# A change to a kernel

A Trainium2 kernel in Tile for eight cores. Each change is traced through the code before it is run; then its result is given, and at the end why.

## The inputs

From the reference program:

~~~python
kernel_name = 'mk_adj_preln_d2_adj_r2_c40eba'
_drawn_inputs = setup_float32
def setup_float32(seed: int=0):
    np.random.seed(seed)
    _w = jnp.asarray
    def _rec_inputs():
        import jax
        import jax.numpy as jnp
        _gk = jax.random.key(0)
        x = -0.0002037 + 1 * jax.random.normal(jax.random.fold_in(_gk, 1), (5000, 128), jnp.float32)
        _a = jax.random.bernoulli(jax.random.fold_in(_gk, 2), 0.0032, (5000, 5000))
        _af = _a.astype(jnp.float32)
        adj = _af
        return (x, adj)
    x, adj = _rec_inputs()
    def _L0_gnn_setup():
        import jax, jax.numpy as jnp
        import numpy as np
        N = 5000
        F = 128
        C = 16
        AL = 0.1
        EPS = 1e-12
        key = jax.random.key(0)
        k1, k2, k3, k4 = jax.random.split(key, 4)
        A = (jax.random.uniform(k1, (N, N)) > 0.99).astype(jnp.float32)
        x = jax.random.normal(k2, (N, F), dtype=jnp.float32)
        h0 = jax.random.normal(k3, (N, F), dtype=jnp.float32)
        labels = jax.random.randint(k4, (N,), 0, C)
        y = jax.nn.one_hot(labels, C, dtype=jnp.float32)
        return {'input': x, 'A': A, 'h0': h0, 'y': y}
    _L0_gnn_all = _L0_gnn_setup()
    _L0_gnn_in = {k: v for k, v in _L0_gnn_all.items() if k in ('h0', 'y')}
    del _L0_gnn_all
    def _L1_gnn_setup():
        import jax, jax.numpy as jnp
        import numpy as np
        N = 4096
        D = 128
        ALPHA = 0.2
        NEG_INF = -9000000000000000.0
        key = jax.random.key(0)
        k1, k2, k3, k4, k5, k6 = jax.random.split(key, 6)
        inputs = jax.random.normal(k1, (N, D), dtype=jnp.float32)
        adj = (jax.random.uniform(k2, (N, N)) < 32.0 / N).astype(jnp.float32)
        adj = jnp.maximum(adj, jnp.eye(N, dtype=jnp.float32))
        cmt_weight = jax.random.uniform(k3, (N, 1), dtype=jnp.float32)
        W = jax.random.normal(k4, (D, D), dtype=jnp.float32) * (1.0 / np.sqrt(D))
        a1 = jax.random.normal(k5, (D, 1), dtype=jnp.float32) * 0.1
        a2 = jax.random.normal(k6, (D, 1), dtype=jnp.float32) * 0.1
        return {'inputs': inputs, 'adj': adj, 'cmt_weight': cmt_weight, 'W': W, 'a1': a1, 'a2': a2}
    _L1_gnn_all = _L1_gnn_setup()
    _L1_gnn_in = {k: v for k, v in _L1_gnn_all.items() if k in ('cmt_weight', 'W', 'a1', 'a2')}
    del _L1_gnn_all
    return {'x': x, 'adj': adj, 'L0_gnn_h0': _L0_gnn_in['h0'], 'L0_gnn_y': _L0_gnn_in['y'], 'L1_gnn_cmt_weight': _L1_gnn_in['cmt_weight'], 'L1_gnn_W': _L1_gnn_in['W'], 'L1_gnn_a1': _L1_gnn_in['a1'], 'L1_gnn_a2': _L1_gnn_in['a2']}
def setup_float32(seed=0):
    import zlib
    import numpy as np
    out = dict(_drawn_inputs(seed))
    spreads = {}
    factors = {'L1_gnn_a1': 3.676}
    for name, (base, spread) in spreads.items():
        noise = np.random.default_rng([zlib.crc32(name.encode()), seed]).standard_normal(out[name].shape)
        drawn = base * np.exp(spread * noise) if base else spread * noise
        out[name] = jnp.asarray(drawn.astype(out[name].dtype))
    for name, factor in factors.items():
        out[name] = (out[name] * factor).astype(out[name].dtype)
    return out
def setup_inputs():
    return {k: jnp.asarray(v).astype(jnp.bfloat16) for k, v in setup_float32(0).items()}
~~~

## The kernel

This version passes the check below.

~~~python
from contextlib import ExitStack
import concourse.bass as bass
from concourse import mybir
from concourse.masks import make_identity
AF = mybir.ActivationFunctionType
ALU = mybir.AluOpType
BF = mybir.dt.bfloat16
F32 = mybir.dt.float32
U16 = mybir.dt.uint16
ET = mybir.EngineType
N, D, C = 5000, 128, 16
NT, NB, P = 40, 5, 128
NR = 8
TAIL = N - P
DUP = NT * P - N
PW = 136
HW_ = PW // 2
F0 = 40.0
EPS = 1e-5
TINY = 1e-30
RW = 64
E1 = 3
def input_shard_spec():
    return {}
def kernel(tc, ins, outs):
    nc = tc.nc
    V, S, G, T = nc.vector, nc.scalar, nc.gpsimd, nc.tensor
    x, adj, h0, y = ins["x"], ins["adj"], ins["L0_gnn_h0"], ins["L0_gnn_y"]
    W, a1, a2 = ins["L1_gnn_W"], ins["L1_gnn_a1"], ins["L1_gnn_a2"]
    out = outs[0]
    pid = nc.partition_id()
    base4 = nc.s_assert_within(pid * 640 + 4 * P - (pid // 7) * DUP, 0, TAIL,
                               skip_runtime_bounds_check_because="4480 + 512 - 120 is the largest value, at pid 7")
    def row0(b):
        return pid * 640 + b * P if b < 4 else base4
    with (
        tc.sbuf_pool(name="cst", bufs=1) as cst,
        tc.sbuf_pool(name="big", bufs=1) as big,
        tc.sbuf_pool(name="rot", bufs=2) as rot,
        tc.sbuf_pool(name="sml", bufs=2) as sml,
        tc.tile_pool(name="drm", bufs=1, space=bass.MemoryType.DRAM) as drm,
        tc.psum_pool(name="pst", bufs=1) as pst,
        ExitStack() as late,
    ):
        xs = big.tile([P, NB, D], BF, name="xs")
        hown = cst.tile([P, NB, D], BF, name="hown")
        at = big.tile([P, NB, NT, P], BF, name="at")
        h = big.tile([P, NT, D], BF, name="h")
        attn = cst.tile([P, NB, P], BF, name="attn")
        yt = cst.tile([P, NT, 32], BF, name="yt")
        wn = cst.tile([P, D], BF, name="wn")
        av = cst.tile([P, 2], BF, name="av")
        h0s = cst.tile([P, NB, D], BF, name="h0s")
        V.memset(yt[:], 0.0)
        nc.sync.dma_start(out=xs[:, 0:4, :], in_=x[bass.ds(row0(0), 4 * P), :].rearrange("(b p) f -> p b f", p=P))
        nc.sync.dma_start(out=xs[:, 4, :], in_=x[bass.ds(row0(4), P), :])
        nc.scalar.dma_start(out=yt[:, 0:NT - 1, 0:C], in_=y[0:(NT - 1) * P, :].rearrange("(t p) c -> p t c", p=P))
        nc.scalar.dma_start(out=yt[:, NT - 1, 0:C], in_=y[TAIL:N, :])
        G.dma_start(out=wn[:], in_=W[:, :])
        G.dma_start(out=av[:, 0:1], in_=a2[:, :])
        G.dma_start(out=av[:, 1:2], in_=a1[:, :])
        S.preload_act_table_set("natural_log_exp_and_others")
        def load_at(b, lo, hi):
            nc.sync.dma_start_transpose(out=at[:, b, lo:hi, :], in_=adj[bass.ds(row0(b), P), lo * P:hi * P])
        load_at(0, 0, NT - 1)
        nc.sync.dma_start(out=attn[:, 0:4, :], in_=adj[bass.ds(row0(0), 4 * P), TAIL:N].rearrange("(b p) f -> p b f", p=P))
        nc.sync.dma_start(out=attn[:, 4, :], in_=adj[bass.ds(row0(4), P), TAIL:N])
        nc.sync.dma_start(out=h0s[:, 0:4, :], in_=h0[bass.ds(row0(0), 4 * P), :].rearrange("(b p) f -> p b f", p=P))
        nc.sync.dma_start(out=h0s[:, 4, :], in_=h0[bass.ds(row0(4), P), :])
        ident = cst.tile([P, P], BF, name="ident")
        make_identity(nc, ident[:])
        idtiny = cst.tile([P, P], BF, name="idtiny")
        V.tensor_scalar(out=idtiny[:], in0=ident[:], scalar1=TINY, scalar2=None, op0=ALU.mult)
        onesb = cst.tile([P, P], BF, name="onesb")
        V.memset(onesb[:], 1.0)
        epst = cst.tile([P, 1], F32, name="epst")
        V.memset(epst[:], EPS)
        val = cst.tile([P, NT], BF, name="val")
        V.memset(val[:], 1.0)
        V.memset(val[0:DUP, NT - 1:NT], 0.0)
        vlast = cst.tile([P, RW], BF, name="vlast")
        V.memset(vlast[:], 1.0)
        V.memset(vlast[0:DUP, :], 0.0)
        vown = cst.tile([P, NB], F32, name="vown")
        V.tensor_copy(out=vown[:], in_=val[:, bass.ds(pid * NB, NB)])
        y4 = cst.tile([P, 10, P], BF, name="y4")
        own4 = cst.tile([P, NB, P], BF, name="own4")
        wcat = cst.tile([P, D + 2], BF, name="wcat")
        xh = cst.tile([P, NB, D], F32, name="xh")
        x1 = cst.tile([P, NB, D], F32, name="x1")
        x1p = cst.tile([P, NB, D], F32, name="x1p")
        x1d = drm.tile([NB * P, D], F32, name="x1d")
        payf = [cst.tile([P, n, HW_], F32, name=f"payf{k}") for k, n in enumerate((E1, NB - E1))]
        every = [big.tile([P, NR, n, HW_], F32, name=f"every{k}") for k, n in enumerate((E1, NB - E1))]
        for t in payf:
            V.memset(t[:], 0.0)
        rrow = cst.tile([P, NB, P], BF, name="rrow")
        fin = [cst.tile([P, n, D], BF, name=f"fin{k}") for k, n in enumerate((3, 2))]
        gath = [big.tile([P, NR, n, D], BF, name=f"gath{k}") for k, n in enumerate((3, 2))]
        with tc.psum_pool(name="psA", bufs=1) as psA, tc.psum_pool(name="psS", bufs=1) as psS:
            def y_prep():
                for q0, q1 in ((0, 8), (8, 10)):
                    tp = pst.tile([P, 8, P], BF, name="tp")
                    for q in range(q0, q1):
                        T.transpose(tp[:, q - q0, :], yt[:, 4 * q:4 * q + 4, :].rearrange("p a c -> p (a c)"), ident[:])
                    S.activation(out=y4[:, q0:q1, :], in_=tp[:, 0:q1 - q0, :], func=AF.Copy)
                yown = cst.tile([P, NB, 4, 32], BF, name="yown")
                V.tensor_copy(out=yown[:], in_=yt[:, bass.ds(pid * NB, NB), None, :].to_broadcast([P, NB, 4, 32]))
                tp = pst.tile([P, 8, P], BF, name="tp")
                for b in range(NB):
                    T.transpose(tp[:, b, :], yown[:, b, :, :].rearrange("p a c -> p (a c)"), ident[:])
                S.activation(out=own4[:], in_=tp[:, 0:NB, :], func=AF.Copy)
            def w_prep():
                tp = pst.tile([P, 8, P], BF, name="tp")
                T.transpose(tp[:, 0, :], wn[:], ident[:])
                wt = cst.tile([P, P], BF, name="wt")
                V.tensor_copy(out=wt[:], in_=tp[:, 0, :])
                tpf = pst.tile([P, 2], F32, name="tp")
                T.matmul(tpf[:], lhsT=wt[:], rhs=av[:], start=True, stop=True)
                V.tensor_copy(out=wcat[:, 0:D], in_=wn[:])
                V.tensor_copy(out=wcat[:, D:D + 2], in_=tpf[:])
            def tail_prep():
                tp = pst.tile([P, 8, P], BF, name="tp")
                for b in range(NB):
                    T.transpose(tp[:, b, :], attn[:, b, :], ident[:])
                V.tensor_copy(out=at[:, :, NT - 1, :], in_=tp[:, 0:NB, :])
            def warm(n):
                wm = psA.tile([P, D], F32, name="acc", bufs=2)
                for _ in range(n):
                    T.matmul(wm[:], lhsT=ident[:], rhs=onesb[:], start=True, stop=True)
            def ln_own():
                st = sml.tile([P, NB, 6], F32, name="st")
                for t in range(NB):
                    V.bn_stats(out=st[:, t, :], in_=xs[:, t, :])
                mv = sml.tile([P, 4, NB], F32, name="mv")
                s, d, m2, _ = (mv[:, k, :] for k in range(4))
                V.tensor_tensor(out=d, in0=st[:, :, 1], in1=st[:, :, 4], op=ALU.subtract)
                V.tensor_tensor(out=m2, in0=st[:, :, 2], in1=st[:, :, 5], op=ALU.add)
                V.tensor_tensor(out=s, in0=st[:, :, 1], in1=st[:, :, 4], op=ALU.add)
                V.tensor_tensor(out=d, in0=d, in1=d, op=ALU.mult)
                V.scalar_tensor_tensor(out=m2, in0=d, scalar=32.0, in1=m2, op0=ALU.mult, op1=ALU.add)
                rs = sml.tile([P, NB], F32, name="rs")
                S.activation(out=rs[:], in_=m2, func=AF.Ln, scale=1.0 / D, bias=epst[:])
                S.activation(out=rs[:], in_=rs[:], func=AF.Exp, scale=-0.5)
                V.tensor_tensor(out=rs[:], in0=rs[:], in1=vown[:], op=ALU.mult)
                nmr = sml.tile([P, NB], F32, name="nmr")
                V.scalar_tensor_tensor(out=nmr[:], in0=s, scalar=-0.5, in1=rs[:], op0=ALU.mult, op1=ALU.mult)
                for t in range(NB):
                    if t < 3:
                        V.tensor_scalar(out=hown[:, t, :], in0=xs[:, t, :], scalar1=rs[:, t:t + 1],
                                        scalar2=nmr[:, t:t + 1], op0=ALU.mult, op1=ALU.add)
                    else:
                        S.activation(out=hown[:, t, :], in_=xs[:, t, :], func=AF.Relu,
                                     scale=rs[:, t:t + 1], bias=nmr[:, t:t + 1])
                V.tensor_scalar(out=hown[:, 0:3, :], in0=hown[:, 0:3, :], scalar1=0.0, scalar2=None, op0=ALU.max)
            LAG = 4
            THIRDS = ((0, 3, 8), (3, 6, 20), (6, 10, 35))
            tiles = {}
            rsums = psA.tile([P, 8, RW], F32, name="rsums")
            def scores(b, t, mid=lambda: None):
                q0, q1, _ = THIRDS[t]
                ss = rot.tile([P, 16, P], BF, name="ss", bufs=LAG + 3)
                ab = rot.tile([P, 16, P], BF, name="ab", bufs=LAG + 2)
                tiles[b, t] = ss, ab
                sp = [psS.tile([P, 4, P], F32, name=f"sp{g}") for g in range(4)]
                def half(gs):
                    for q in range(q0, q1):
                        for g in gs:
                            T.matmul(sp[g][:, q - q0, :], lhsT=y4[32 * g:32 * g + 32, q, :],
                                     rhs=own4[32 * g:32 * g + 32, b, :], start=True, stop=True,
                                     tile_position=(32 * g, 0))
                    for g in gs:
                        S.activation(out=ss[:, g:4 * (q1 - q0):4, :], in_=sp[g][:, 0:q1 - q0, :], func=AF.Copy)
                half((0, 1))
                mid()
                half((2, 3))
            def mult(b, t):
                q0, q1, p0 = THIRDS[t]
                ss, ab = tiles[b, t]
                n, k = 4 * (q1 - q0), p0 - 4 * q0
                G.tensor_tensor(out=ss[:, k:n, :], in0=ss[:, k:n, :], in1=at[:, b, p0:4 * q1, :], op=ALU.mult)
                V.tensor_tensor(out=ss[:, 0:k, :], in0=ss[:, 0:k, :], in1=at[:, b, 4 * q0:p0, :], op=ALU.mult)
            def absol(b, t, part):
                q0, q1, p0 = THIRDS[t]
                ss, ab = tiles[b, t]
                n, k = 4 * (q1 - q0), p0 - 4 * q0
                lo, hi = ((0, k), (k, n))[part]
                V.tensor_scalar(out=ab[:, lo:hi, :].bitcast(U16), in0=ss[:, lo:hi, :].bitcast(U16),
                                scalar1=0x7FFF, scalar2=None, op0=ALU.bitwise_and)
            def prod(b, t):
                q0, q1, _ = THIRDS[t]
                ss, ab = tiles[b, t]
                if t == 0:
                    tiles[b] = psA.tile([P, D], F32, name="acc", bufs=2), rsums[:, b, :]
                for j in range(4 * q0, 4 * q1):
                    T.matmul(tiles[b][0][:], lhsT=ss[:, j - 4 * q0, :], rhs=h[:, j, :], start=(j == 0), stop=(j == NT - 1))
            def rowsum(b, t):
                q0, q1, _ = THIRDS[t]
                ss, ab = tiles[b, t]
                for j in range(4 * q0, 4 * q1):
                    T.matmul(tiles[b][1], lhsT=ab[:, j - 4 * q0, :], rhs=vlast[:] if j == NT - 1 else onesb[:, 0:RW], start=(j == 0), stop=(j == NT - 1))
            def chain(b):
                acc, rsum = tiles[b]
                ri = sml.tile([P, 1], F32, name="ri")
                st = sml.tile([P, 6], F32, name="st2")
                mv = sml.tile([P, 2], F32, name="mv2")
                rs = sml.tile([P, 1], F32, name="rs2")
                nmr = sml.tile([P, 1], F32, name="nmr2")
                h2 = sml.tile([P, D], BF, name="h2")
                h2t = sml.tile([P, P], BF, name="h2t")
                f1 = sml.tile([P, 1], F32, name="f1")
                dg = sml.tile([P, P], BF, name="dg")
                pk, bb = (0, b) if b < E1 else (1, b - E1)
                pay = payf[pk][:].bitcast(BF)
                pf = payf[pk][:, bb, D // 2 + 1:D // 2 + 4]
                held = {}
                def s0():
                    V.tensor_scalar(out=ri[:], in0=rsum[:, 0:1], scalar1=1e-12, scalar2=1.0 / 0.9, op0=ALU.max, op1=ALU.mult)
                def s1():
                    V.reciprocal(out=ri[:], in_=ri[:])
                def s2():
                    V.scalar_tensor_tensor(out=x1[:, b, :], in0=acc[:], scalar=ri[:], in1=xh[:, b, :],
                                           op0=ALU.mult, op1=ALU.add)
                    nc.sync.dma_start(out=x1d[b * P:(b + 1) * P, :], in_=x1[:, b, :])
                def s3():
                    V.bn_stats(out=st[:], in_=x1[:, b, :])
                def s4():
                    V.bn_aggr(out=mv[:], in_=st[:])
                def s4a():
                    S.activation(out=rs[:], in_=mv[:, 1:2], func=AF.Ln, bias=epst[:])
                    S.activation(out=rs[:], in_=rs[:], func=AF.Exp, scale=-0.5)
                def s5():
                    V.scalar_tensor_tensor(out=nmr[:], in0=mv[:, 0:1], scalar=-1.0, in1=rs[:], op0=ALU.mult, op1=ALU.mult)
                def s5a():
                    S.activation(out=h2[:], in_=x1[:, b, :], func=AF.Relu, scale=rs[:], bias=nmr[:])
                def s6():
                    tp = held["tp"] = pst.tile([P, P], BF, name="tp")
                    T.transpose(tp[:], h2[:], ident[:])
                def s6a():
                    V.tensor_copy(out=h2t[:], in_=held["tp"][:])
                def s7():
                    wp = held["wp"] = pst.tile([P, D + 2], F32, name="tp")
                    T.matmul(wp[:], lhsT=h2t[:], rhs=wcat[:], start=True, stop=True)
                def s7a():
                    wp = held["wp"]
                    V.tensor_scalar(out=f1[:], in0=wp[:, D + 1:D + 2], scalar1=F0, scalar2=-F0, op0=ALU.min, op1=ALU.max)
                    V.tensor_scalar(out=pay[:, bb, 0:D], in0=wp[:, 0:D], scalar1=vown[:, b:b + 1], scalar2=None, op0=ALU.mult)
                    V.tensor_copy(out=pf[:, 0:1], in_=wp[:, D:D + 1])
                    G.tensor_copy(out=pay[:, bb, D:D + 1], in_=vown[:, b:b + 1])
                def s7b():
                    S.activation(out=f1[:], in_=f1[:], func=AF.Exp, scale=0.8)
                    S.activation(out=pf[:, 1:2], in_=pf[:, 0:1], func=AF.Exp)
                    S.activation(out=pf[:, 2:3], in_=pf[:, 0:1], func=AF.Exp, scale=0.2)
                def s8():
                    V.tensor_scalar(out=dg[:], in0=ident[:], scalar1=f1[:], scalar2=None, op0=ALU.mult)
                def s9():
                    held["rp"] = pst.tile([P, P], F32, name="tp")
                    T.matmul(held["rp"][:], lhsT=onesb[:], rhs=dg[:], start=True, stop=True)
                def s9a():
                    S.activation(out=rrow[:, b, :], in_=held["rp"][:], func=AF.Copy)
                return {(1, "v"): s0, (1, "a"): s1, (1, "b"): s2, (1, "c"): s3, (2, "a"): s4, (3, "m"): s4a,
                        (3, "v"): s5, (3, "e"): s5a, (4, "q"): s6, (5, "v"): s6a, (5, "q"): s7,
                        (6, "v"): s7a, (6, "e"): s7b, (6, "b"): s8, (6, "q"): s9, (7, "m"): s9a}
            live = []
            def slot(i, name):
                for i0, c in live:
                    if (i - i0, name) in c:
                        c[i - i0, name]()
            halves = [(b, k) for b in range(NB) for k in range(2)]
            def mask():
                if not halves:
                    return
                b, k = halves.pop(0)
                lo, hi = 20 * k, 20 * k + 20
                V.tensor_scalar(out=at[:, b, lo:hi, :], in0=at[:, b, lo:hi, :], scalar1=0.0, scalar2=None, op0=ALU.is_gt)
            with tc.manual_schedule(engines={ET.PE, ET.Activation, ET.DVE, ET.Pool}):
                ln_own()
                y_prep()
                w_prep()
                with tc.collective(replica_groups=[list(range(8))], shared_outs=[h[:]], sems=1) as ch:
                    ch.remote_dma_broadcast_einops(h[:].rearrange("p (r b) f -> p r b f", r=NR), hown[:],
                                                   remote_sem=ch.sems[0], repeat="R p b f -> S p R b f")
                    ch.wait_inc(ch.sems[0], 16, acquire=[h[:]])
                for b in range(1, NB):
                    cuts = (0, NT - 1) if b < NB - 1 else (0, 24, NT - 1)
                    for lo, hi in zip(cuts, cuts[1:]):
                        load_at(b, lo, hi)
                order = [(b, t) for b in range(NB) for t in range(3)]
                def send(k):
                    cc.remote_dma_broadcast_einops(every[k][:], payf[k][:], remote_sem=cc.sems[k], repeat="R p b f -> S p R b f")
                last = len(order)
                for i in range(last + LAG + 8):
                    done = order[i - LAG] if LAG <= i < last + LAG else None
                    def mid():
                        slot(i, "m")
                        if done:
                            prod(*done)
                    if i < last:
                        scores(*order[i], mid=mid)
                    else:
                        mid()
                    if done:
                        rowsum(*done)
                    if i == 2:
                        tail_prep()
                    if i == 3:
                        V.scalar_tensor_tensor(out=xh[:], in0=h0s[:], scalar=0.1, in1=xs[:], op0=ALU.mult, op1=ALU.add)
                    slot(i, "p")
                    slot(i, "v")
                    slot(i, "e")
                    if i < last:
                        mult(*order[i])
                    slot(i, "a")
                    if i < last:
                        absol(*order[i], 0)
                    slot(i, "b")
                    if 1 <= i < last + 1:
                        absol(*order[i - 1], 1)
                    slot(i, "c")
                    if done and done[1] == 2:
                        live.append((i, chain(done[0])))
                    slot(i, "q")
                    if i == last:
                        cc = late.enter_context(tc.collective(
                            replica_groups=[list(range(8))], shared_outs=[t[:] for t in every + gath], sems=4))
                    if i == 8 + LAG + 6:
                        send(0)
                    if i >= last:
                        mask()
                while halves:
                    mask()
                send(1)
            nc.sync.dma_start(out=x1p[:], in_=x1d[:].rearrange("(p b) f -> p b f", b=NB))
        with tc.psum_pool(name="ps2", bufs=1, reuse_waits="tile") as ps2:
            for k in range(2):
                cc.wait_inc(cc.sems[k], 16, acquire=[every[k][:]])
            accs = ps2.tile([P, NB, 512], F32, name="accs")
            uu = ps2.tile([P, D + 1], F32, name="uu")
            seen = 0
            atr = at[:].rearrange("p b (r c) i -> p b r c i", r=NR)
            for k, n in enumerate((E1, NB - E1)):
                ev = every[k][:].bitcast(BF)
                sc = every[k][:, :, :, D // 2 + 2:D // 2 + 4]
                for r in range(NR):
                    xw = rot.tile([P, max(E1, NB - E1), NB * P], BF, name="xw")
                    ww = rot.tile([P, max(E1, NB - E1), NB * P], BF, name="ww")
                    xv, wv = (t[:].rearrange("p t (b i) -> p b t i", b=NB) for t in (xw, ww))
                    for t in range(n):
                        V.tensor_scalar(out=xw[:, t, :], in0=rrow[:].rearrange("p b i -> p (b i)"), scalar1=sc[:, r, t, 0:1],
                                        scalar2=sc[:, r, t, 1:2], op0=ALU.mult, op1=ALU.max)
                    np_ = 1 if (k == 0 or r % 2 == 1) else 0
                    cb = k * E1
                    V.tensor_tensor(out=wv[:, :, 0:n - np_, :], in0=xv[:, :, 0:n - np_, :],
                                    in1=atr[:, :, r, cb:cb + n - np_, :], op=ALU.mult)
                    if np_:
                        G.tensor_tensor(out=wv[:, :, n - 1, :], in0=xv[:, :, n - 1, :], in1=atr[:, :, r, cb + n - 1, :], op=ALU.mult)
                    for t in range(n):
                        last = seen == NT - 1
                        T.matmul(uu[:], lhsT=onesb[:], rhs=ev[:, r, t, 0:D + 1], start=(seen == 0), stop=last)
                        for b in range(NB):
                            T.matmul(accs[:, b, 0:D + 1], lhsT=ww[:, t, b::NB], rhs=ev[:, r, t, 0:D + 1],
                                     start=(seen == 0), stop=False)
                        seen += 1
            us = cst.tile([P, D + 1], BF, name="us")
            V.tensor_copy(out=us[:], in_=uu[:])
            rd = cst.tile([P, NB], F32, name="rd")
            for b in range(NB):
                T.matmul(accs[:, b, 0:D + 1], lhsT=idtiny[:], rhs=us[:], start=False, stop=True)
            for k, (b0, b1) in enumerate(((0, 3), (3, 5))):
                V.reciprocal(out=rd[:, b0:b1], in_=accs[:, b0:b1, D])
                nu = sml.tile([P, 3, D], F32, name="nu")
                for b in range(b0, b1):
                    S.activation(out=nu[:, b - b0, :], in_=accs[:, b, 0:D], func=AF.Relu, scale=rd[:, b:b + 1])
                V.tensor_tensor(out=fin[k][:], in0=nu[:, 0:b1 - b0, :], in1=x1p[:, b0:b1, :], op=ALU.add)
                cc.remote_dma_broadcast_einops(gath[k][:], fin[k][:], remote_sem=cc.sems[2 + k], repeat="R p b f -> S p R b f")
            for k, (b0, b1) in enumerate(((0, 3), (3, 5))):
                cc.wait_inc(cc.sems[2 + k], 16, acquire=[gath[k][:]])
                nb = b1 - b0
                eng = (nc.sync, nc.scalar)[k]
                eng.dma_start(out=out[0:7 * 640, :].rearrange("(r p b) f -> p r b f", r=7, b=NB)[:, :, b0:b1, :],
                              in_=gath[k][:, 0:7, :, :])
                eng.dma_start(out=out[4480:4990, :].rearrange("(p b) f -> p b f", b=NB)[:, b0:b1, :],
                              in_=gath[k][0:102, 7, :, :])
                if k == 0:
                    eng.dma_start(out=out[4990:4992, :][None], in_=gath[k][102:103, 7, 0:2, :])
                    eng.dma_start(out=out[4992:4993, :][None], in_=gath[k][126:127, 7, 2:3, :])
                else:
                    eng.dma_start(out=out[4993:4995, :][None], in_=gath[k][126:127, 7, 0:2, :])
                eng.dma_start(out=out[4995:5000, :][None][:, b0:b1, :], in_=gath[k][127:128, 7, :, :])
~~~

## The check

Each version is built for the chip and then run in the instruction-level simulator with its race detector on. The run must end, and the outputs must be finite and agree with the reference within bounds. A version can fail by a data race, a semaphore race, a deadlock, NaN or inf, wrong values, a read of memory that it has not written, or a refusal by the build. The simulator fills memory that was never written with NaN and refuses most reads of bytes that still belong to an earlier tile. Tile gives a tile its slot at its first write; tiles of one tag take their slots in the order in which the code first writes them, while other ready work may be reordered; a deadlock over slots is found when the kernel is built.

## Change 1, to the kernel above

~~~diff
--- before.py
+++ after.py
@@ -92,8 +92,9 @@
         x1d = drm.tile([NB * P, D], F32, name="x1d")
         payf = [cst.tile([P, n, HW_], F32, name=f"payf{k}") for k, n in enumerate((E1, NB - E1))]
         every = [big.tile([P, NR, n, HW_], F32, name=f"every{k}") for k, n in enumerate((E1, NB - E1))]
-        for t in payf:
-            V.memset(t[:], 0.0)
+        for t, b0, b1 in zip(payf, (0, E1), (E1, NB)):
+            G.memset(t[:], 0.0)
+            G.tensor_copy(out=t[:].bitcast(BF)[:, :, D], in_=vown[:, b0:b1])
         rrow = cst.tile([P, NB, P], BF, name="rrow")
         fin = [cst.tile([P, n, D], BF, name=f"fin{k}") for k, n in enumerate((3, 2))]
         gath = [big.tile([P, NR, n, D], BF, name=f"gath{k}") for k, n in enumerate((3, 2))]
@@ -154,7 +155,7 @@
                                      scale=rs[:, t:t + 1], bias=nmr[:, t:t + 1])
                 V.tensor_scalar(out=hown[:, 0:3, :], in0=hown[:, 0:3, :], scalar1=0.0, scalar2=None, op0=ALU.max)
             LAG = 4
-            THIRDS = ((0, 3, 8), (3, 6, 20), (6, 10, 35))
+            THIRDS = ((0, 3, 7), (3, 6, 19), (6, 10, 34))
             tiles = {}
             rsums = psA.tile([P, 8, RW], F32, name="rsums")
             def scores(b, t, mid=lambda: None):
@@ -246,7 +247,6 @@
                     V.tensor_scalar(out=f1[:], in0=wp[:, D + 1:D + 2], scalar1=F0, scalar2=-F0, op0=ALU.min, op1=ALU.max)
                     V.tensor_scalar(out=pay[:, bb, 0:D], in0=wp[:, 0:D], scalar1=vown[:, b:b + 1], scalar2=None, op0=ALU.mult)
                     V.tensor_copy(out=pf[:, 0:1], in_=wp[:, D:D + 1])
-                    G.tensor_copy(out=pay[:, bb, D:D + 1], in_=vown[:, b:b + 1])
                 def s7b():
                     S.activation(out=f1[:], in_=f1[:], func=AF.Exp, scale=0.8)
                     S.activation(out=pf[:, 1:2], in_=pf[:, 0:1], func=AF.Exp)
@@ -266,12 +266,8 @@
                 for i0, c in live:
                     if (i - i0, name) in c:
                         c[i - i0, name]()
-            halves = [(b, k) for b in range(NB) for k in range(2)]
-            def mask():
-                if not halves:
-                    return
-                b, k = halves.pop(0)
-                lo, hi = 20 * k, 20 * k + 20
+            def mask(b, t):
+                lo, hi = 4 * THIRDS[t][0], 4 * THIRDS[t][1]
                 V.tensor_scalar(out=at[:, b, lo:hi, :], in0=at[:, b, lo:hi, :], scalar1=0.0, scalar2=None, op0=ALU.is_gt)
             with tc.manual_schedule(engines={ET.PE, ET.Activation, ET.DVE, ET.Pool}):
                 ln_own()
@@ -289,18 +285,23 @@
                 def send(k):
                     cc.remote_dma_broadcast_einops(every[k][:], payf[k][:], remote_sem=cc.sems[k], repeat="R p b f -> S p R b f")
                 last = len(order)
+                made = 0
                 for i in range(last + LAG + 8):
-                    done = order[i - LAG] if LAG <= i < last + LAG else None
+                    lag = LAG if i < 8 else 3 if i < 11 else 2
+                    done = []
+                    while made < min(i - lag + 1, last):
+                        done.append(order[made])
+                        made += 1
                     def mid():
                         slot(i, "m")
-                        if done:
-                            prod(*done)
+                        for d in done:
+                            prod(*d)
                     if i < last:
                         scores(*order[i], mid=mid)
                     else:
                         mid()
-                    if done:
-                        rowsum(*done)
+                    for d in done:
+                        rowsum(*d)
                     if i == 2:
                         tail_prep()
                     if i == 3:
@@ -316,19 +317,15 @@
                     slot(i, "b")
                     if 1 <= i < last + 1:
                         absol(*order[i - 1], 1)
+                        mask(*order[i - 1])
                     slot(i, "c")
-                    if done and done[1] == 2:
-                        live.append((i, chain(done[0])))
+                    live += [(i, chain(b)) for b, t in done if t == 2]
                     slot(i, "q")
                     if i == last:
                         cc = late.enter_context(tc.collective(
                             replica_groups=[list(range(8))], shared_outs=[t[:] for t in every + gath], sems=4))
-                    if i == 8 + LAG + 6:
+                    if i == 17:
                         send(0)
-                    if i >= last:
-                        mask()
-                while halves:
-                    mask()
                 send(1)
             nc.sync.dma_start(out=x1p[:], in_=x1d[:].rearrange("(p b) f -> p b f", b=NB))
         with tc.psum_pool(name="ps2", bufs=1, reuse_waits="tile") as ps2:
~~~

### Trace

1. The diff, hunk by hunk.
 - Payload set-up: `payf` is cleared by `G.memset` instead of `V.memset`. New `G.tensor_copy` calls put `vown[:, b0:b1]` in bf16 column D of each `payf`.
 - `THIRDS`: the split points `p0` become 7, 19, 34 (SBUF tags `ss` and `ab`, and `at`).
 - `s7a`: loses its per-block copy of `vown` into column D.
 - `mask`: now takes `(b, t)` and rewrites `at[:, b, 4*q0:4*q1, :]`; the `halves` list goes.
 - Main loop: `done` becomes a list, with lag 4 for i<8, 3 for i<11, then 2. This moves `prod`, `rowsum` (PSUM `acc`, `rsums`) and the `chain` of blocks 1 to 4 (PSUM tag `tp`).
 - `mask(*order[i - 1])` now follows `absol(*order[i - 1], 1)` in the loop. `live` takes one entry per finished block. `send(0)` moves from i=18 to i=17.

2. Payload column. `vown` is written by `V.tensor_copy(out=vown[:], ...)` before the new Pool copy reads it. Both are SBUF, so Pool may touch them. Viewed as bf16, column D=128 is half of fp32 column 64. `pf` begins at `D // 2 + 1` = 65, and `pay[:, bb, 0:D]` ends at bf16 column 127. Nothing later overwrites column 128, and the slices `(0, E1)` and `(E1, NB)` have widths 3 and 2, as the `payf` tiles do. The memset and copy on Pool act on the same partitions, and Tile tracks the dependency anyway. This closes.

3. Split points. For t=0, n=12 and k=7; for t=1, n=12 and k=19-12=7; for t=2, n=16 and k=34-24=10. `mult` and `absol` both derive their ranges from `p0`, so the parts meet at k and cover 0..n. No gap appears.

4. Mask position. Does it change `at` before a multiply reads it? At trip i, `mask(*order[i - 1])` follows `mult(*order[i - 1])`, issued one trip earlier. Its Pool half is a tracked write-after-read, and `absol(*order[i - 1], 1)`, just ahead on DVE, already needs that Pool result. The ranges 0..12, 12..24, 24..40 over i=1..15 cover all fifteen thirds. Column 39 is filled by `tail_prep` at i=2, before `mult(0, 2)` in the same trip and the mask at i=3. The mask is complete before the attention phase reads `atr`.

5. The new `done` schedule, by hand.
 - i=4,5,6,7: orders 0,1,2,3.
 - i=8: lag 3, bound 6, so orders 4 and 5.
 - i=9: order 6. i=10: order 7.
 - i=11: lag 2, bound 10, so orders 8 and 9.
 - i=12 to 16: orders 10 to 14, one each.
 The tightest `rowsum` is for order i-2, whose second `absol` was issued at i-1, so the data is in issue order. The `ss` slot (7 buffers) needed at trip i belongs to order i-7, consumed by trip i-3. The `ab` slot (6) belongs to order i-6, consumed by i-2. Neither blocks.

6. Block ends: order 2 at i=6, order 5 at i=8, order 8 at i=11, order 11 at i=13, order 14 at i=16. So `i0` is 6, 8, 11, 13, 16, where the old loop gave 6, 9, 12, 15, 18. `acc` has two buffers: block 2 begins at i=9 and needs block 0's, read by `s2` at i=7. Block 3 begins at i=11 and needs block 1's, read at i=9. Block 4 begins at i=14 and needs block 2's, read at i=12. `acc` survives the closer spacing.

7. Does `tp` survive it? `pst` has `bufs=1`, and `s6`, `s7`, `s9` all make a tile named `tp`, so there is one slot. PSUM leaves no second: `tp` 1 bank, `acc` 2, `rsums` 1 (8*64*4 = 2048 bytes) and `sp0..sp3` 4, which makes the 8 banks the Trainium skill's PSUM page gives. A chain uses the slot from `(4, "q")` to `(7, "m")`:
 - chain 0 (i0=6): `s6` at 10 q, `s6a` at 11 v, `s7` at 11 q, `s7a` at 12 v, `s9` at 12 q, `s9a` at 13 m.
 - chain 1 (i0=8): `s6` at 12 q, `s6a` at 13 v, `s7` at 13 q.
 With a spacing of three, chain 1's `s6` fell at 13 q, after `s9a` at 13 m. Now `slot(12, "q")` runs chain 0's `s9` and then, since `live` is in that order, chain 1's `s6`, with no reader of chain 0's tile between.

8. Who frees the slot? The tile written by `T.matmul(held["rp"][:], lhsT=onesb[:], rhs=dg[:], ...)` is read by `S.activation(out=rrow[:, b, :], in_=held["rp"][:], func=AF.Copy)` in `s9a`. The transpose in chain 1's `s6` is the first write of the next `tp`, so on PE it must wait for `s9a` on ACT.

9. Can ACT reach `s9a`? At i=13, which is below `last`=15, `scores(*order[13], mid=mid)` runs `half((0, 1))` first. Its PE matmuls write `sp[0]` and `sp[1]`, and `S.activation(out=ss[:, g:4 * (q1 - q0):4, :], in_=sp[g]...)` reads them on ACT. Only afterwards does `mid()` issue `slot(13, "m")` with `s9a`. Those matmuls stand on PE behind chain 1's `s6`. `manual_schedule` names both PE and Activation, so the written order holds on both. The cycle is:
 - PE: chain 1 `s6` waits for ACT `s9a`.
 - ACT: `s9a` stands behind the two copies of scores(13).
 - Those copies wait for PE matmuls standing behind `s6`.
 The skill's PSUM page describes the ACT queue as strict FIFO and PE matmuls as starting in program order, so hardware has no way round it either.

10. Could another instruction break the cycle? First writes of one tag stay in code order, so `s6` cannot take the slot before `s9`, and nothing else reads `held["rp"]`. DVE's `s6a` for chain 1 comes later still. The cycle stands.

11. The second short spacing: chain 2 (i0=11) has `s9` at 17 q and chain 3 (i0=13) has `s6` at 17 q. At i=18 no scores are issued, so `s9a` at 18 m has no copies of new scores ahead of it. That pair would merely stall. Chains 1 to 2 and 3 to 4 are three apart and fit as before.

12. `send(0)` at i=17: the payload of block 2 is finished by `s7a` at 17 v and `s7b` at 17 e, both before the send, and `cc` exists from i=15. Chain 4 ends with `s9a` at trip 23, inside `range(27)`. No premature send is visible.

13. Weighing: payload, masking, `acc`, `ss` and `ab` close. The single `tp` slot does not: chain 1's transpose at trip 12 needs a release that ACT can issue only after PE work behind that transpose. This holds on every schedule that keeps the manual order, and a slot cycle is found at build. The forecast is a deadlock, met before any value is computed.

Verdict before the run: it deadlocks (chance of passing: 4 in 100).

### Result

The version deadlocked.

~~~text
concourse.bass_interp.DeadlockException: Deadlock detected!
Tile tp_985 (needed by I-986, InstMatmult from kernel.py::239) is waiting for a slot of tag 'tp' (without tag= or offset=, a tile's tag is its name) of pool 'pst' (bufs=1); all of that tag's slots are held by tp_983.
If the tiles on a line above must be live at the same time, raise bufs= for their tag or give some of them another tag.
Core 0, ins I-993, InstMatmult from kernel.py::170 deadlocked waiting for instruction I-986, InstMatmult from kernel.py::239 to start in instruction I-993
Core 0, ins I-994, InstMatmult from kernel.py::170 deadlocked waiting for instruction I-993, InstMatmult from kernel.py::170 to start in instruction I-994
Core 0, ins I-995, InstMatmult from kernel.py::170 deadlocked waiting for instruction I-993, InstMatmult from kernel.py::170 to start in instruction I-995
Core 0, ins I-998, InstMatmult from kernel.py::170 deadlocked waiting for instruction I-997, InstMatmult from kernels/tile_own_e
~~~

## Trying a fix

Steps 7 to 9 found it: tp_985, first written by I-986 (line 239), is chain 1's transpose, and tp_983 is chain 0's `rp`. I-993 to I-995 and I-998 (line 170) are scores matmuls; the message is cut there. The repair issues `s9a`'s copy inside `s9`, before that transpose; PSUM has no spare bank.

~~~diff
--- before.py
+++ after.py
@@ -257,9 +257,8 @@
                     held["rp"] = pst.tile([P, P], F32, name="tp")
                     T.matmul(held["rp"][:], lhsT=onesb[:], rhs=dg[:], start=True, stop=True)
-                def s9a():
                     S.activation(out=rrow[:, b, :], in_=held["rp"][:], func=AF.Copy)
                 return {(1, "v"): s0, (1, "a"): s1, (1, "b"): s2, (1, "c"): s3, (2, "a"): s4, (3, "m"): s4a,
                         (3, "v"): s5, (3, "e"): s5a, (4, "q"): s6, (5, "v"): s6a, (5, "q"): s7,
-                        (6, "v"): s7a, (6, "e"): s7b, (6, "b"): s8, (6, "q"): s9, (7, "m"): s9a}
+                        (6, "v"): s7a, (6, "e"): s7b, (6, "b"): s8, (6, "q"): s9}
             live = []
             def slot(i, name):
~~~

At trips 12 and 17 the older chain stands first in `live`, so its matmul and ACT copy precede the younger transpose. The copy waits only for `s9`, whose `dg` comes from slot b of the same trip; the scores copies of trip 13 stand behind it. No bank or buffer is added. Other `tp` uses remain disjoint, and `acc`, `ss`, `ab` and `sml` have enough buffers. A hidden fault in the earlier `send(0)` or the moved masks is the remaining risk. Chance of passing: 89 in 100.

The patched version passed the check.

The run confirms that the program builds and passes with `s9a`'s copy inside `s9`; it was not run on a chip. The patch cures the fault and keeps all the parts of the change. It gives up an overlap only in chain 0, whose ACT copy now stands ahead of all the score copies of trip 13 and waits for `s9`; no other chain's `s9` is followed by a trip with scores. By the code only trip 12 had the cycle, and at trip 17 the patch merely puts the copy ahead of the younger transpose. No run tested either trip alone.

## Why change 1 failed

The rule that decides the case comes from the code and the message: with one slot and under a manual schedule, its release must not be written behind work on its engine that waits for that slot's next first write. `manual_schedule` names both PE and Activation, so neither order can move.

Before the change the block ends were three trips apart, which put chain 1's `s6` at 13 "q", after chain 0's `s9a` at 13 "m".

On a chip. The build stops while the instructions are being ordered, so no program exists and nothing reaches a chip.

The trace in hindsight. The forecast of a deadlock was right. Steps 7 to 9 decided it, and they hold.

Step 11's view that the pair of chains 2 and 3 "would merely stall" agrees with the code: at trip 18 no scores precede `s9a`. It was not run in that form, since the build stopped earlier, and in the patched version `s9a` is already issued in trip 17.

The patched version keeps the payload copy, the new split points, the moved mask, the varying lag and `send(0)` at trip 17. Its pass agrees with steps 2 to 6 and 12 for this check, though it tests none of them alone. No step rested on left-out lines.

To carry over. When a change shortens the spacing of pipelined chains that share a one-slot tag under a manual schedule, list each first write and last read by trip and phase, and check that no last read is queued on its engine behind work waiting for the next first write.
